# A change to a kernel

A Trainium2 kernel in raw Bass. Each change is traced through the code before it is run; then its result is given, and at the end why.

## The inputs

The reference program's inputs, by name, type and shape:

~~~text
x: float32 [128, 64, 256]
adj: float32 [64, 64]
L0_gnn_W1: float32 [512, 256]
L0_gnn_b1: float32 [512]
L0_gnn_g1: float32 [512]
L0_gnn_be1: float32 [512]
L0_gnn_W2: float32 [256, 512]
L0_gnn_b2: float32 [256]
L0_gnn_g2: float32 [256]
L0_gnn_be2: float32 [256]
L1_gnn_Wc: float32 [256, 256]
L1_gnn_bc: float32 [256]
L1_gnn_g1: float32 [256]
L1_gnn_be1: float32 [256]
L1_gnn_Wq: float32 [256, 256]
L1_gnn_Wk: float32 [256, 256]
L1_gnn_Wv: float32 [256, 256]
L1_gnn_Wo: float32 [256, 256]
L1_gnn_bo: float32 [256]
L1_gnn_g2: float32 [256]
L1_gnn_be2: float32 [256]
L1_gnn_W1: float32 [256, 512]
L1_gnn_b1: float32 [512]
L1_gnn_W2: float32 [512, 256]
L1_gnn_b2: float32 [256]
L1_gnn_g3: float32 [256]
L1_gnn_be3: float32 [256]
L2_gnn_Wg0: float32 [256, 256]
L2_gnn_bg0: float32 [256]
L2_gnn_Wg1: float32 [256, 256]
L2_gnn_bg1: float32 [256]
L2_gnn_Wih: float32 [4, 1024, 256]
L2_gnn_Whh: float32 [4, 1024, 256]
L2_gnn_bih: float32 [4, 1024]
L2_gnn_bhh: float32 [4, 1024]
L3_gnn_W: float32 [256, 256]
L3_gnn_a: float32 [512, 1]
~~~

## The kernel

This version passes the check below. Parts that the changes do not touch are left out, as marked.

~~~python
import itertools
from contextlib import ExitStack
import concourse.bass as bass
from concourse import mybir
F32 = mybir.dt.float32
F16 = mybir.dt.float16
ALU = mybir.AluOpType
ACT = mybir.ActivationFunctionType
AX = mybir.AxisListType
P = 128
BATCH, NODES, DIM = 128, 64, 256
HID = 2 * DIM
# ... lines 13 to 17 left out
HT = HID // P
TILE = 512
# ... lines 20 to 22 left out
STREAMS = 2
ROUNDS = TILES // STREAMS
BANKS = 4
# ... lines 26 to 331 left out
def build(nc, x, adj, adj_t, wpack, w3t, cols, rows, out):
    ctx = ExitStack()
    with ctx:
        def sb(name, shape, dt=F32):
            return ctx.enter_context(nc.sbuf_tensor(name, shape, dt))
        def sem(name):
            return ctx.enter_context(nc.semaphore(name))
# ... lines 339 to 362 left out
        hl_a = [sb(f"hl_a_{s}", [P, 2, KT, TILE], F16) for s in range(STREAMS)]
# ... lines 364 to 377 left out
        ps = [ctx.enter_context(nc.psum_tensor(f"ps_{s}", [P, BANKS, 512], F32)) for s in range(STREAMS)]
# ... lines 379 to 385 left out
            at, width = W_AT[name]
            a = at + k * width + c0
            return w_hi[:, a:a + n], w_lo[:, a:a + n]
        def vec(name, m):
            return col[:, C_AT[name][0] + m:C_AT[name][0] + m + 1]
        def vecs(name):
            a, n = C_AT[name]
            return col[:, a:a + n]
        def row_of(name):
            return row[:, ROWS.index(name), :].unsqueeze(1).broadcast_to([P, BLK, DIM])
        def product(o, l, r, first, last):
            nc.tensor.matmul(o, l[0], r[0], start=first, stop=False, skip_group_check=True)
            nc.tensor.matmul(o, l[0], r[1], start=False, stop=False, skip_group_check=True)
            return nc.tensor.matmul(o, l[1], r[0], start=False, stop=last, skip_group_check=True)
        def quarters(to, of, matrix):
            for f in range(KT):
                for c in (slice(0, P // 2), slice(P // 2, P)):
                    for batch in range(P // NODES):
                        n = slice(batch * NODES, (batch + 1) * NODES)
                        mm = nc.tensor.matmul(to(f, batch)[c, :], of(f)[n, c], matrix[n, n], start=True, stop=True)
            return mm
        def keep_clock(bank, count):
            for j in range(count):
                nc.tensor.matmul(bank, w_hi[:, 0:P], w_hi[:, 0:512], start=True, stop=True, skip_group_check=True)
        def zeros_like(ap):
            z = zero[:, 0:1]
            while len(z.shape) < len(ap.shape):
                z = z.unsqueeze(1)
            return z.broadcast_to(list(ap.shape))
        def by_token(s, b):
            return ps[s][:, b:b + 2, :].rearrange("p b (c f) -> p (b c) f", f=DIM)
        def by_feature(s, b):
            return ps[s][:, b:b + KT, :]
        h_in = [sems(f"h_in_{i}") for i in range(2)]
        x3_in = sems("x3_in")
        used = []
        with ExitStack() as pctx:
            def psem(name):
                used.append(pctx.enter_context(nc.semaphore(name)))
                return used[-1]
            def psems(name):
                return [psem(f"{name}_{s}") for s in range(STREAMS)]
            zeroed = psem("zeroed")
            adj_in = psem("adj_in")
            vec_in = psem("vec_in")
            row_in = psem("row_in")
            w_in = [psem(f"w_in_{b}") for b in range(STAGES)]
            unit_hi = psem("unit_hi")
            unit_lo = psem("unit_lo")
            ident_ok = psem("ident_ok")
            step = psem("step")
            rows_ok = psem("rows_ok")
            inv_ok = psem("inv_ok")
            begun = psem("square_begun")
            set_ok = psem("set_ok")
            pow_ok = psem("pow_ok")
            gcn_ps = psem("gcn_ps")
            sq_ps = psem("sq_ps")
            sq_ready = psem("sq_ready")
            x_in, agg_ps, agg_hi, agg_lo, hid_ps, hid_out, hid_stats, hid_stored = (
                psems(n) for n in ("p1_x_in", "agg_ps", "agg_hi", "agg_lo", "hid_ps", "hid_out", "hid_stats", "hid_stored"))
            bn_step, bn_pow = psem("bn1_step"), psem("bn1_pow")
            hid = [pool_mem[s][:, 0:HT * TILE].rearrange("p (m n) -> p m n", m=HT) for s in range(STREAMS)]
            stage = [pool_mem[b][:, HT * TILE:HT * TILE + UNIT] for b in range(STAGES)]
            first_hid = [pool_mem[s][:, HT * TILE:2 * HT * TILE].rearrange("p (m n) -> p m n", m=HT)
                         for s in range(STREAMS)]
            w3t_sb = t[0]
            ones = x1[0][:, 0, 0:P]
            scaled = x1[0][:, 1, 0:P]
            sym = x1[0][0:NODES, 2, 0:NODES]
            powr = x1[0][0:NODES, 3, 0:NODES]
            junk = x1[1][0:NODES, 0, 0:NODES]
            junk_full = x1[1][:, 1, 0:P]
            scaled_row = xb[1][:, :, :]
            tr_part = setup[0:NODES, 0:1]
            inv_tr = setup[0:NODES, 1:2]
            lam_part = setup[0:NODES, 2:4]
            rsum, csum, diag, deg, dinv = (setup[:, 8 + j:9 + j] for j in range(5))
            lam_r, lam_c = setup[:, 13:14], setup[:, 14:15]
            lam_v = setup[:, 16:18]
# ... lines 466 to 472 stand in the diff
                return buf.rearrange('p k (b c n) -> p (k b) c n', c=P // NODES, n=NODES)
            hid_bank = [[2, 3, 0, 1], [2, 0, 1, 2]]
            block = pctx.enter_context(nc.Block())
            @block.sync
            def _(sp):
                sp.wait_ge(zeroed, 2)
                for b in range(2):
                    d = slice(b * NODES, (b + 1) * NODES)
                    sp.dma_start(a_bd[d, d], adj).then_inc(adj_in, 16)
                    sp.dma_start(at_bd[d, d], adj_t).then_inc(adj_in, 16)
                for s in range(STREAMS):
                    sp.dma_start(xa[s][:, :, :], x_tiles[1, s]).then_inc(x_in[s], 16)
                sp.dma_start(stage[0], wpack[:, 0:UNIT]).then_inc(w_in[0], 16)
                sp.dma_start(col[:, :], cols).then_inc(vec_in, 16)
                sp.dma_start(stage[1], wpack[:, UNIT:2 * UNIT]).then_inc(w_in[1], 16)
                sp.dma_start(w3t_sb[:, 0:KT, :], w3t).then_inc(vec_in, 16)
                sp.dma_start(row[:, :, :], rows.partition_broadcast(P)).then_inc(row_in, 16)
                def store(s, n):
                    sp.wait_ge(hid_out[s], n * HT + 1)
                    sp.dma_start(h_tiles[bass.ds(n, 1), s].rearrange("o p m n -> (o p) m n"), hid[s])\
                        .then_inc(hid_stored[s], 16)
                def load_unit(r, b):
                    sp.wait_ge(unit_lo, r * STAGES + b - (STAGES - 1))
                    sp.dma_start(stage[b], wpack[:, bass.ds(r * (STAGES * UNIT) + b * UNIT, UNIT)]).then_inc(w_in[b], 16)
                def load_x(s, r, tile):
# ... lines 498 to 512 stand in the diff
                for s in range(STREAMS):
                    sp.wait_ge(unit_lo, UNITS)
                    sp.wait_ge(hid_stored[s], 17)
                    sp.dma_start(first_hid[s], h_tiles[1, s]).then_inc(h_in[1][s], 16)
                for s in range(STREAMS):
                    sp.wait_ge(hid_stored[s], 16 * (ROUNDS - 1) + 1)
            @block.gpsimd
            def _(pool):
                nc.gpsimd.memset(a_bd[:, :], 0.0).then_inc(zeroed, 1)
                nc.gpsimd.memset(at_bd[:, :], 0.0).then_inc(zeroed, 1)
                nc.gpsimd.memset(ident[:, :], 0.0).then_inc(ident_ok, 1)
                nc.gpsimd.memset(ones, 1.0).then_inc(ident_ok, 1)
                nc.gpsimd.memset(nhalf[:, :], -0.5).then_inc(ident_ok, 1)
                nc.gpsimd.memset(zero[:, :], 0.0).then_inc(ident_ok, 1)
                pool.wait_ge(ident_ok, 4)
                nc.gpsimd.memset(sums[:, :], 0.0)
                nc.gpsimd.memset(gbias[:, :, :], 0.0)
                for s in range(STREAMS):
                    nc.gpsimd.memset(stats[s][:, :, 6:8], 0.0)
                    nc.gpsimd.memset(stats[s][:, :, 8:9], DIM * EPS)
                nc.gpsimd.affine_select(out=ident[:, :], in_=ident[:, :], compare_op=ALU.not_equal, fill=1.0, base=0,
                                        pattern=[[-1, P]], channel_multiplier=1).then_inc(ident_ok, 1)
                pool.wait_ge(step, 5)
                nc.gpsimd.tensor_tensor(dinv, deg, nhalf[:, 0:1], ALU.pow).then_inc(pow_ok, 1)
                pool.wait_ge(adj_in, 64)
                nc.gpsimd.tensor_scalar(mask3[:, :], a_bd[:, :], 0.0, MASK_L3, ALU.is_equal, ALU.mult).then_inc(set_ok, 1)
                done = 1
                for b in range(P // NODES):
                    d = slice(b * NODES, (b + 1) * NODES)
                    for twice in range(2):
                        pool.wait_ge(set_ok, done)
                        nc.gpsimd.tensor_scalar(mask1[d, twice * NODES:(twice + 1) * NODES], a_bd[d, d], 0.0, MASK_L1,
                                                ALU.is_le, ALU.mult).then_inc(set_ok, 1)
                        done += 1
                pool.wait_ge(set_ok, done)
                pool.wait_ge(vec_in, 32)
                nc.gpsimd.tensor_tensor(lstm_b[:, :], vecs("bih"), vecs("bhh"), ALU.add).then_inc(set_ok, 1)
                pool.wait_ge(set_ok, done + 1)
                for g in (GATE_I, GATE_F, GATE_O):
                    part = lstm_b[:, :].rearrange("p (w g k) -> p w g k", g=4, k=KT)[:, :, g, :]
                    half = nc.gpsimd.tensor_scalar(part, part, 0.5, None, ALU.mult)
                half.then_inc(set_ok, 1)
                pool.wait_ge(set_ok, done + 2)
                pool.wait_ge(row_in, 16)
                g0 = ROWS.index("bg0")
                nc.gpsimd.tensor_scalar(scaled_row[:, 2:4, :], row[:, g0:g0 + 2, :], WSCALE, None, ALU.mult).then_inc(set_ok, 1)
                done += 3
                pool.wait_ge(set_ok, done)
                for p in (0, 32, 64):
                    one = slice(p, p + 1)
                    nc.gpsimd.tensor_copy(gbias[one, :, :], scaled_row[one, 2:4, :]).then_inc(set_ok, 1)
                    done += 1
                    pool.wait_ge(set_ok, done)
                one = slice(64, 65)
                nc.gpsimd.tensor_tensor(gbias[one, :, :], scaled_row[one, 2:4, :], gbias[one, :, :], ALU.subtract)                    .then_inc(set_ok, 1)
                pool.wait_ge(set_ok, done + 1)
                pool.wait_ge(bn_step, 2 * HT + 1)
                nc.gpsimd.tensor_tensor(small[:, 24:24 + HT], small[:, 16:16 + HT], nhalf[:, 0:HT], ALU.pow)\
                    .then_inc(bn_pow, 1)
            @block.scalar
            def _(act):
                act.wait_ge(ident_ok, 5)
                for s in range(STREAMS):
                    nc.scalar.activation(small[:, 40 + s:41 + s], ident[:, 0:1], ACT.Copy).then_inc(hid_out[s], 1)
                def unit_high(r, b):
                    act.wait_ge(w_in[b], r * 16 + 16)
                    nc.scalar.activation(w_hi[:, bass.ds(r * (STAGES * UNIT) + b * UNIT, UNIT)], stage[b], ACT.Copy,
                                         scale=WSCALE).then_inc(unit_hi, 1)
# ... lines 581 to 593 stand in the diff
                    part = slice(j * P, (j + 1) * P)
                    nc.scalar.copy(sums[0:1, part], SUMS[0:1, :])
                    nc.scalar.copy(sums[64:65, part], SUMS[64:65, :])
                    nc.scalar.copy(sums[32:33, part], SUMS[32:33, :]).then_inc(rows_ok, 1)
# ... lines 598 to 612 stand in the diff
                pe.wait_ge(ident_ok, 5)
                nc.tensor.transpose(GCN, scaled, ident[:, :])
                nc.tensor.matmul(SUMS, ones, at_bd[:, :], start=True, stop=True).then_inc(gcn_ps, 1)
                def square(j, which):
                    pe.wait_ge(sq_ready, j * 3 + 2 + which)
                    pe.sem_inc(begun, 1)
                    if which == 0:
                        nc.tensor.matmul(TR, ones[0:NODES, :], tr_part, start=True, stop=True)
                    nc.tensor.matmul(SQ, powr, powr, start=True, stop=True).then_inc(sq_ps, 1)
                def aggregate(s, n):
                    pe.wait_ge(x_in[s], n * 16)
                    pe.wait_ge(hid_out[s], n * HT - HT + 1)
                    pe.sem_inc(begun, 1)
                    for b in range(BLK):
                        mm = quarters(lambda f, batch: ps[s][:, batch, (f * BLK + b) * NODES:(f * BLK + b + 1) * NODES],
                                      lambda f: xa[s][:, b, f * P:(f + 1) * P], gcn_t)
                    mm.then_inc(agg_ps[s], 1)
                def hidden(s, n, ms):
                    agg = hl_a[s]
                    for m in ms:
                        if m == 0:
                            pe.wait_ge(agg_lo[s], n)
                        if hid_bank[s][m] in hid_bank[s][:m]:
                            pe.wait_ge(hid_out[s], n * HT - HT + 2)
                        for k in range(KT):
                            mm = product(ps[s][:, hid_bank[s][m], :], weight("l0_w1", k, m * P, P),
# ... lines 639 to 655 stand in the diff
                for half in range(2):
                    for kt in range(KT):
                        for ot in range(KT):
                            nc.tensor.matmul(WA[:, half * KT + kt:half * KT + kt + 1], w3t_sb[:, ot, kt * P:(kt + 1) * P],
                                             vec("a", half * KT + ot), start=(ot == 0), stop=(ot == KT - 1))
                hidden(1, ROUNDS, range(HT))
                pe.wait_ge(hid_out[0], ROUNDS * HT + 1)
                keep_clock(ps[0][:, 2, :], 19)
            @block.vector
            def _(dve):
                for s in range(STREAMS):
                    nc.vector.memset(small[:, 42 + s:43 + s], 0.0).then_inc(hid_stats[s], 1)
                    nc.vector.memset(small[:, 44 + s:45 + s], 0.0).then_inc(hid_stored[s], 1)
                    nc.vector.memset(small[:, 46 + s:47 + s], 0.0).then_inc(h_in[0][s], 16)
                def unit_low(r, b):
                    part = bass.ds(r * (STAGES * UNIT) + b * UNIT, UNIT)
# ... lines 672 to 677 stand in the diff
                nc.vector.reduce_sum(csum, at_bd[:, :], axis=AX.X).then_inc(step, 1)
                nc.vector.tensor_tensor_reduce(junk_full, a_bd[:, :], ident[:, :], 1.0, 0.0, ALU.mult, ALU.add,
                                               diag).then_inc(step, 1)
                dve.wait_ge(step, 3)
                nc.vector.scalar_tensor_tensor(deg, rsum, 1.0, csum, ALU.add, ALU.add).then_inc(step, 1)
                dve.wait_ge(step, 4)
                nc.vector.tensor_tensor(deg, deg, diag, ALU.subtract).then_inc(step, 1)
                dve.wait_ge(pow_ok, 1)
                nc.vector.tensor_tensor(junk_full, a_bd[:, :], ident[:, :], ALU.add).then_inc(sq_ready, 1)
                dve.wait_ge(sq_ready, 1)
# ... lines 688 to 693 stand in the diff
                nc.vector.tensor_scalar(sym, sym, 0.5, None, ALU.mult).then_inc(step, 1)
                dve.wait_ge(step, 9)
                nc.vector.tensor_copy(powr, sym).then_inc(step, 1)
                dve.wait_ge(step, 10)
                nc.vector.tensor_tensor_reduce(junk, powr, powr, 1.0, 0.0, ALU.mult, ALU.add, tr_part)\
                    .then_inc(sq_ready, 1)
                dve.wait_ge(rows_ok, HALF)
                for j in range(HALF):
                    part = slice(j * P, (j + 1) * P)
                    nc.vector.tensor_tensor(sums[32:33, part], SUMS[32:33, :], sums[32:33, part], ALU.subtract)
                unit_low(0, 1)
                def square(j, which):
                    dve.wait_ge(sq_ps, j * 2 + which + 1)
                    if which == 0:
                        nc.vector.reciprocal(inv_tr, TR[0:NODES, :]).then_inc(inv_ok, 1)
                        dve.wait_ge(inv_ok, j + 1)
                        nc.vector.tensor_scalar(powr, SQ, inv_tr, None, ALU.mult).then_inc(sq_ready, 1)
                    else:
                        nc.vector.tensor_copy(powr, SQ).then_inc(sq_ready, 1)
# ... lines 713 to 722 stand in the diff
                        st = nc.vector.bn_stats(bnst1[:, m, bass.ds(r * STREAMS + s, 1), :]
                                                .rearrange("p o c -> p (o c)"), hid[s][:, m, :])
                    if HT - 1 in ms:
# ... lines 726 to 747 stand in the diff
                    dve.wait_ge(hid_out[1], (ROUNDS - 1) * HT + m + 2)
                    nc.vector.bn_stats(bnst1[:, m, TILES - 1, :], hid[1][:, m, :]).then_inc(bn_step, 1)
                    dve.wait_ge(bn_step, 2 * m + 1)
                    nc.vector.bn_aggr(small[:, 2 * m:2 * m + 2], bnst1[:, m, :, :].rearrange("p t c -> p (t c)"))\
                        .then_inc(bn_step, 1)
                m_v = small[:, 0:2 * HT].rearrange("p (m c) -> p m c", c=2)
                dve.wait_ge(bn_step, 2 * HT)
                nc.vector.tensor_scalar(small[:, 16:16 + HT], m_v[:, :, 1], EPS, None, ALU.add).then_inc(bn_step, 1)
                dve.wait_ge(bn_pow, 1)
                nc.vector.tensor_tensor(bn1[:, 0, :], vecs("g1"), small[:, 24:24 + HT], ALU.mult).then_inc(bn_step, 1)
                dve.wait_ge(bn_step, 2 * HT + 2)
                nc.vector.tensor_tensor(small[:, 32:32 + HT], m_v[:, :, 0], bn1[:, 0, :], ALU.mult).then_inc(bn_step, 1)
                dve.wait_ge(bn_step, 2 * HT + 3)
                nc.vector.tensor_tensor(bn1[:, 1, :], vecs("be1"), small[:, 32:32 + HT], ALU.subtract).then_inc(bn_step, 1)
        with ExitStack() as pctx:
            aff_act, aff_dve, rel_hi, rel_lo, o_ps, o_out, o_stats, o_stored = (
                sems(n) for n in ("aff_act", "aff_dve", "rel_hi", "rel_lo", "o_ps", "o_out", "o_stats", "o_stored"))
            hid = [hid, first_hid]
            hl = [[hl_a[s], hl_b[s]] for s in range(STREAMS)]
            bn_step = sem("bn2_step")
            bn_pow = sem("bn2_pow")
            set2_ok = sem("set2_ok")
            block = pctx.enter_context(nc.Block())
            @block.sync
            def _(sp):
                for done in used:
                    sp.sem_clear(done)
                def store(s, n):
                    sp.wait_ge(o_out[s], n * KT + 1)
                    sp.dma_start(o_tiles[bass.ds(n - 1, 1), s].rearrange("o p m n -> (o p) m n"), act_in[s][:, :, :])\
                        .then_inc(o_stored[s], 16)
                with sp.Fori(1, ROUNDS // 2) as r:
                    for i in range(2):
                        for s in range(STREAMS):
                            sp.wait_ge(rel_lo[s], (r * 2 + i - 1) * HT)
                            sp.dma_start(hid[i][s], h_tiles[bass.ds(r * 2 + i, 1), s].rearrange("o p m n -> (o p) m n"))\
                                .then_inc(h_in[i][s], 16)
                        for s in range(STREAMS):
                            store(s, r * 2 + i - 1)
                for s in range(STREAMS):
                    sp.dma_start(xa[s][:, :, :], x_tiles[ROUNDS - 1, s]).then_inc(x3_in[s], 16)
                for s in range(STREAMS):
                    store(s, ROUNDS - 1)
                for s in range(STREAMS):
                    sp.wait_ge(o_stored[s], 16 * (ROUNDS - 1) + 1)
            @block.scalar
            def _(act):
                def affine(s, r, i):
                    act.wait_ge(h_in[i][s], r * 16 + 16)
                    nc.scalar.activation(hid[i][s][:, 0, :], hid[i][s][:, 0, :], ACT.Identity, bias=bn1[:, 1, 0:1],
                                         scale=bn1[:, 0, 0:1]).then_inc(aff_act[s], 1)
                def high(s, r, i):
                    act.wait_ge(o_ps[s], r * 2 + i + 1)
                    for m in range(HT):
                        if m == 0:
                            act.wait_ge(aff_act[s], r * 2 + i + 1)
                        else:
                            act.wait_ge(aff_dve[s], (r * 2 + i) * (HT - 1) + m)
                        nc.scalar.activation(hl[s][m // KT][:, 0, m % KT, :], hid[i][s][:, m, :], ACT.Relu)\
                            .then_inc(rel_hi[s], 1)
                def out_bias(s, n):
                    act.wait_ge(o_ps[s], n + 1)
                    act.wait_ge(o_stored[s], n * 16 - 15)
                    act.wait_ge(o_stats[s], n)
                    for m in range(KT):
                        nc.scalar.activation(act_in[s][:, m, :], ps[s][:, m, :], ACT.Identity, bias=vec("b2", m),
                                             scale=UNSCALE).then_inc(o_out[s], 1)
                for s in range(STREAMS):
                    nc.scalar.activation(small[:, 40 + s:41 + s], ident[:, 0:1], ACT.Copy).then_inc(o_out[s], 1)
                affine(0, 0, 0)
                affine(1, 0, 0)
                high(0, 0, 0)
                affine(0, 0, 1)
                high(1, 0, 0)
                with act.Fori(0, ROUNDS // 2 - 1) as r:
                    affine(1, r, 1)
                    high(0, r, 1)
                    out_bias(0, r * 2 + 1)
                    affine(0, r + 1, 0)
                    high(1, r, 1)
# ... lines 828 to 846 left out
            def _(dve):
# ... lines 848 to 856 left out
                def low(s, r, i):
                    for m in range(HT):
                        dve.wait_ge(rel_hi[s], (r * 2 + i) * HT + m + 1)
                        nc.vector.scalar_tensor_tensor(hl[s][m // KT][:, 1, m % KT, :], hid[i][s][:, m, :], 0.0,
                                                       hl[s][m // KT][:, 0, m % KT, :], ALU.max, ALU.subtract)\
# ... lines 862 to 873 left out
                with dve.Fori(0, ROUNDS // 2 - 1) as r:
# ... lines 875 to 899 left out
                nc.vector.tensor_tensor(w3a[:, 1, :, DIM:DIM + 2], wa_by_k, w3a[:, 0, :, DIM:DIM + 2], ALU.subtract)
# ... lines 901 to 908 left out
                nc.vector.scalar_tensor_tensor(cheb_t[:, :], at_bd[:, :], lam_c, ident[:, :], ALU.mult, ALU.subtract)
# ... lines 910 to 925 left out
                nc.vector.tensor_tensor(bn2[:, 1, :], vecs("be2"), small[:, 32:32 + KT], ALU.subtract).then_inc(bn_step, 1)
            @block.tensor
            def _(pe):
                def second(s, n):
                    pe.wait_ge(o_out[s], n * KT - KT + 1)
                    for k in range(HT):
                        pe.wait_ge(rel_lo[s], n * HT - (HT - 1 - k))
                        half = hl[s][k // KT]
                        for m in range(KT):
                            mm = product(ps[s][:, m, :], weight("l0_w2", k, m * P, P),
                                         (half[:, 0, k % KT, :], half[:, 1, k % KT, :]), k == 0, k == HT - 1)
                    mm.then_inc(o_ps[s], 1)
                keep_clock(ps[0][:, 2, :], 13)
                with pe.Fori(0, ROUNDS) as r:
                    for s in range(STREAMS):
                        second(s, r + 1)
                keep_clock(ps[0][:, 2, :], 24)
        with ExitStack() as pctx:
            def psems(name):
                return [pctx.enter_context(nc.semaphore(f"{name}_{s}")) for s in range(STREAMS)]
# ... lines 946 to 997 left out
            FEAT_DST = {"xp": hl_a, "x1": hl_b, "o": hl_a, "x2": hl_b, "m0": hl_a, "m1": hl_b, "h1": hl_a, "xc": hl_b}
# ... lines 999 to 1008 left out
            def gate_place(s, h, g, m, w):
                c = (g in (GATE_G, GATE_O)) * HTOK + m * w
                return ps[s][:, (BANK_B if g in (GATE_F, GATE_O) else BANK_A)[h], c:c + w]
# ... lines 1012 to 1021 left out
            def tok(s, bank):
                return ps[s][:, bank, :].rearrange("p (b f) -> p b f", f=DIM)
            def fea(s, bank):
                return ps[s][:, bank, :].rearrange("p (k n) -> p k n", k=KT)
            def feat(s, h, which):
                if which in MIX_BANK:
                    first, second = MIX_BANK[which][h]
                    return ps[s][:, first:second + 1:second - first, 0:HTOK].rearrange("p c (k b n) -> p k b c n", k=KT, b=HALF)
# ... lines 1030 to 1037 left out
            def scores_of(s, h):
                return ps[s][:, 2 * h:2 * h + PAIRS, 0:HTOK].rearrange("p q (b k) -> p b q k", b=HALF)
# ... lines 1040 to 1066 left out
            pack_hl = {3: hl_b, 4: hl_a}
# ... lines 1068 to 1070 left out
            def gat_bank(s, h, b):
                return ps[s][:, 2 * h + b, :]
# ... lines 1073 to 1080 left out
            def _(sp):
                def load_o(s, tile):
                    sp.dma_start(act_in[s][:, :, :], o_tiles[bass.ds(tile, 1), s].rearrange("o p m n -> (o p) m n"))\
                        .then_inc(o_in[s], 16)
                def load_x(s, tile):
                    sp.dma_start(xa[s][:, :, :], x_tiles[bass.ds(tile, 1), s].rearrange("o p b d -> (o p) b d"))\
                        .then_inc(x_in[s], 16)
                def store(s, n, tile):
                    for h in range(HALVES):
                        sp.wait_ge(*gat_ok.at(s, n, h, "out"))
                    sp.dma_start(out_tiles[bass.ds(tile, 1), s].rearrange("o p b d -> (o p) b d"), xb[s][:, :, :])\
                        .then_inc(out_stored[s], 16)
                def load_next(s, n):
                    for h in range(HALVES):
                        sp.wait_ge(*tok_ps.at(s, n, h, "y"))
                    load_o(s, n - 1)
                    for h in range(HALVES):
                        sp.wait_ge(*ln_step.at(s, n, h, "l1.t1"))
                    load_x(s, n - 1)
                for s in range(STREAMS):
                    load_next(s, 1)
                for s in range(STREAMS):
                    store(s, 1, ROUNDS - 1)
                with sp.Fori(2, ROUNDS) as n:
                    for s in range(STREAMS):
                        load_next(s, n)
                    for s in range(STREAMS):
                        store(s, n, n - 2)
                for s in range(STREAMS):
                    store(s, ROUNDS, ROUNDS - 2)
                for s in range(STREAMS):
                    sp.wait_ge(out_stored[s], 16 * ROUNDS + 1)
            @block.tensor
            def _(pe):
# ... lines 1115 to 1128 left out
                def mix(s, n, h, src, matrix, which, wait_b):
                    banks = MIX_BANK[which][h]
                    pe.sem_inc(begun, 1)
                    for b in range(HALF):
                        wait_b(b)
                        mm = quarters(lambda f, batch: ps[s][:, banks[batch], (f * HALF + b) * NODES:(f * HALF + b + 1) * NODES],
# ... lines 1135 to 1165 left out
                def rows_of(s, h, src, name, ms, out, wait_hi, wait_lo, with_sums=False):
                    hi, lo = (src[:, c, :, tokens(h)] for c in range(2))
                    for j, m in enumerate(ms):
# ... lines 1169 to 1177 left out
                    for j, m in enumerate(ms):
                        for k in range(KT):
                            wait_lo(j + k)
                            mm = nc.tensor.matmul(out[:, j, :], weight(name, k, m * P, P)[0], lo[:, k, :], start=False,
                                                  stop=j == len(ms) - 1 and k == KT - 1, skip_group_check=True)
# ... lines 1183 to 1191 left out
                def conv(s, n, h):
                    dense(s, h, hl_a[s], h * HTOK, "wc", BANK_A[h], *halves_of(s, n, h, "xp")).then_inc(tok_ps.of(s, h), 1)
# ... lines 1194 to 1218 left out
                def turn_probs(s, n, h):
                    pe.wait_ge(*prob_ok.at(s, n, h, "scaled"))
                    for b in range(HALF):
                        for pair in range(PAIRS):
                            c = (b * PAIRS + pair) * P
                            mm = nc.tensor.transpose(ps[s][:, BANK_A[h], c:c + P], prob[s][h][:, b, pair, :], ident[:, :])
                    mm.then_inc(attn_ps.of(s, h), 1)
                def attend(s, n, h):
# ... lines 1227 to 1229 left out
                    for b in range(HALF):
                        for pair in range(PAIRS):
                            for odd in range(2):
                                for batch in range(BATCHES):
# ... lines 1234 to 1236 left out
                                    mm = nc.tensor.matmul(ps[s][d, banks[batch], c:c + NODES],
# ... lines 1238 to 1241 left out
                def attn_out(s, n, h):
                    dense(s, h, hl_a[s], h * HTOK, "wo", BANK_B[h], *halves_of(s, n, h, "o")).then_inc(tok_ps.of(s, h), 1)
# ... lines 1244 to 1261 left out
                def gcn_first(s, n, h):
                    dense(s, h, hl_a[s], h * HTOK, "wg0", BANK_B[h], *halves_of(s, n, h, "m0"), (sums[:, 0:P], gbias[:, 0, :]))\
# ... lines 1264 to 1389 left out
                keep_clock(ps[1][:, 2, :], 6)
# ... lines 1391 to 1393 left out
            def _(act):
# ... lines 1395 to 1428 left out
                def take_probs(s, n, h):
                    act.wait_ge(*attn_ps.at(s, n, h, "probs"))
                    nc.scalar.copy(prob_tr[s][h], ps[s][:, BANK_A[h], :].rearrange("p (b h n) -> p b h n", b=HALF, h=PAIRS))\
# ... lines 1432 to 1476 left out
                def take_wh(s, n, h):
                    at = 8 + (s * HALVES + h) * HALF * 2
                    act.wait_ge(*gat_ps.at(s, n, h, "wh"))
                    nc.scalar.activation(small[:, at:at + 2 * HALF].rearrange("p (b c) -> p b c", b=HALF),
                                         ps[s][:, 2 * h:2 * h + HALF, DIM:DIM + 2], ACT.Copy, scale=-UNSCALE)\
                        .then_inc(gat_ok.of(s, h), 1)
                    nc.scalar.activation(wh[s][h], ps[s][:, 2 * h:2 * h + HALF, 0:DIM], ACT.Copy, scale=UNSCALE)\
# ... lines 1484 to 1545 left out
            def _(dve):
# ... lines 1547 to 1566 left out
                def ln_apply(s, n, h, j, dst):
                    dve.wait_ge(*ln_rstd.at(s, n, h, j))
                    for b in range(h * HALF, (h + 1) * HALF):
                        nc.vector.tensor_scalar(dst[s][:, b, :], t[s][:, b, :], mv[s][:, b, 0:1], rstd[s][:, b:b + 1],
                                                ALU.subtract, ALU.mult).then_inc(ln_out.of(s, h), 1)
                def ln_centre(s, n, h, j):
                    dve.wait_ge(*ln_mv.at(s, n, h, f"{j}.1"))
                    for b in range(h * HALF, (h + 1) * HALF):
                        nc.vector.scalar_tensor_tensor(t[s][:, b, :], t[s][:, b, :], mv[s][:, b, 0:1],
                                                       row[:, ROWS.index(j), :], ALU.subtract, ALU.mult)\
# ... lines 1577 to 1596 left out
                def low(s, n, h, which):
# ... lines 1598 to 1600 left out
                    nc.vector.tensor_tensor(lo, src, hi, ALU.subtract).then_inc(feat_lo.of(s, h), 1)
# ... lines 1602 to 1616 left out
                def mask_scores(s, n, h):
# ... lines 1618 to 1625 left out
                    nc.vector.tensor_tensor(p, p, by_set(smin, s, h), ALU.subtract).then_inc(smax_ok.of(s, h), 1)
# ... lines 1627 to 1644 left out
                def gelu_low(s, n, h):
                    for pair in range(HT // 2):
                        two = slice(2 * pair, 2 * pair + 2)
                        dve.wait_ge(*gelu_hi.at(s, n, h, f"m{2 * pair + 1}"))
                        nc.vector.tensor_tensor(gelu_hl[s][h][:, 1, two, :], gelu[s][h][:, two, :], gelu_hl[s][h][:, 0, two, :],
                                                ALU.subtract).then_inc(gelu_lo.of(s, h), 1)
# ... lines 1651 to 1677 left out
                def cell_out(s, n, h, c):
# ... lines 1679 to 1688 left out
                    if c in SPLIT:
# ... lines 1690 to 1692 left out
                        nc.vector.tensor_tensor(lo, to, hi, ALU.subtract).then_inc(cell_dve.of(s, h), 1)
                def pack_low(s, n, h, p):
                    for step in range(p):
                        src, hi, lo = pack_views(s, h, p, step)
                        dve.wait_ge(*cell_act.at(s, n, h, f"pack{p}.{step}"))
                        nc.vector.tensor_tensor(lo, src, hi, ALU.subtract).then_inc(cell_dve.of(s, h), 1)
# ... lines 1699 to 1814 left out
~~~

## The check

Each version is built for the chip and then run in the instruction-level simulator with its race detector on. The run must end, and the outputs must be finite and agree with the reference within bounds. A version can fail by a data race, a semaphore race, a deadlock, NaN or inf, wrong values, a read of memory that it has not written, or a refusal by the build. The simulator fills memory that was never written with NaN and refuses most reads of bytes that still belong to an earlier tile.

## Change 1, to the kernel above

~~~diff
--- before.py
+++ after.py
@@ -466,7 +466,8 @@
             wa_f = setup[:, 20:20 + 2 * KT]
             spare = ps[1][:, BANKS - 1, :]
             SQ, TR, LAM, WA = spare[0:NODES, 0:NODES], spare[:, 64:65], spare[:, 66:68], spare[:, 72:72 + 2 * KT]
-            GCN, SUMS = (ps[0][:, BANKS - 1, j * P:(j + 1) * P] for j in range(2))
+            GCN = ps[0][:, BANKS - 1, 0:P]
+            SUMS = spare[:, P:2 * P]
             def aggregated(s):
                 return ps[s][:, 0:2, :].rearrange('p c (j n) -> p j c n', n=NODES)
             def by_batch(buf):
@@ -498,15 +499,18 @@
                     sp.wait_ge(agg_ps[s], r)
                     sp.dma_start(xa[s][:, :, :], x_tiles[bass.ds(tile, 1), s].rearrange("o p b d -> (o p) b d"))\
                         .then_inc(x_in[s], 16)
+                load_x(0, 1, 2)
                 for b in range(STAGES):
                     load_unit(1, b)
-                with sp.Fori(1, ROUNDS - 1) as r:
+                load_x(1, 1, 2)
+                with sp.Fori(1, ROUNDS - 2) as r:
                     for s in range(STREAMS):
-                        load_x(s, r, r + 1)
-                    for s in range(STREAMS):
+                        store(s, r)
                         load_unit(r + 1, s)
-                        store(s, r)
-                for s in range(STREAMS):
+                        load_x(s, r + 1, r + 2)
+                for s in range(STREAMS):
+                    store(s, ROUNDS - 2)
+                    load_unit(ROUNDS - 1, s)
                     load_x(s, ROUNDS - 1, 0)
                 for s in range(STREAMS):
                     store(s, ROUNDS - 1)
@@ -581,13 +585,15 @@
                 def agg_high(s, n):
                     act.wait_ge(agg_ps[s], n)
                     nc.scalar.copy(by_batch(hl_a[s][:, 0, :, :]), aggregated(s)).then_inc(agg_hi[s], 1)
-                def hid_bias(s, n):
-                    act.wait_ge(hid_stored[s], n * 16 - 15)
-                    act.wait_ge(hid_stats[s], n)
-                    for m in range(HT):
+                def hid_bias(s, n, ms):
+                    if 0 in ms:
+                        act.wait_ge(hid_stored[s], n * 16 - 15)
+                        act.wait_ge(hid_stats[s], n)
+                    for m in ms:
                         act.wait_ge(hid_ps[s], n * HT - (HT - 1 - m))
                         nc.scalar.activation(hid[s][:, m, :], ps[s][:, hid_bank[s][m], :], ACT.Identity,
                                              bias=vec("b1", m), scale=UNSCALE).then_inc(hid_out[s], 1)
+                agg_high(0, 1)
                 unit_high(0, 0)
                 act.wait_ge(step, 7)
                 for j in range(HALF):
@@ -598,15 +604,18 @@
                 unit_high(0, 1)
                 act.wait_ge(vec_in, 32)
                 with act.Fori(0, ROUNDS - 1) as r:
-                    for s in range(STREAMS):
-                        agg_high(s, r + 1)
-                    for s in range(STREAMS):
-                        unit_high(r + 1, s)
-                        hid_bias(s, r + 1)
-                for s in range(STREAMS):
-                    agg_high(s, ROUNDS)
-                for s in range(STREAMS):
-                    hid_bias(s, ROUNDS)
+                    hid_bias(0, r + 1, range(HT // 2))
+                    agg_high(1, r + 1)
+                    unit_high(r + 1, 0)
+                    hid_bias(0, r + 1, range(HT // 2, HT))
+                    hid_bias(1, r + 1, range(HT // 2))
+                    agg_high(0, r + 2)
+                    unit_high(r + 1, 1)
+                    hid_bias(1, r + 1, range(HT // 2, HT))
+                hid_bias(0, ROUNDS, range(HT // 2))
+                agg_high(1, ROUNDS)
+                hid_bias(0, ROUNDS, range(HT // 2, HT))
+                hid_bias(1, ROUNDS, range(HT))
             @block.tensor
             def _(pe):
                 pe.wait_ge(step, 6)
@@ -639,17 +648,18 @@
                                          (agg[:, 0, k, :], agg[:, 1, k, :]), k == 0, k == KT - 1)
                         mm.then_inc(hid_ps[s], 1)
                 pe.wait_ge(step, 7)
+                aggregate(0, 1)
+                pe.wait_ge(unit_lo, 1)
                 with pe.Fori(0, ROUNDS - 1) as r:
-                    for s in range(STREAMS):
-                        aggregate(s, r + 1)
                     for s in range(STREAMS):
                         hidden(s, r + 1, range(HT // 2))
                         square(r * STREAMS + s, 0)
+                        aggregate(1 - s, r + 1 + s)
                         hidden(s, r + 1, range(HT // 2, HT))
                         square(r * STREAMS + s, 1)
-                for s in range(STREAMS):
-                    aggregate(s, ROUNDS)
-                hidden(0, ROUNDS, range(HT))
+                hidden(0, ROUNDS, range(HT // 2))
+                aggregate(1, ROUNDS)
+                hidden(0, ROUNDS, range(HT // 2, HT))
                 pe.wait_ge(vec_in, 32)
                 pe.wait_ge(sq_ready, 3 * (SQUARINGS // 2) + 3)
                 nc.tensor.matmul(LAM, ones[0:NODES, :], lam_part, start=True, stop=True)
@@ -672,6 +682,10 @@
                     dve.wait_ge(unit_hi, r * STAGES + b + 1)
                     nc.vector.scalar_tensor_tensor(w_lo[:, part], stage[b], WSCALE, w_hi[:, part], ALU.mult,
                                                    ALU.subtract).then_inc(unit_lo, 1)
+                def agg_low(s, n):
+                    dve.wait_ge(agg_hi[s], n)
+                    nc.vector.tensor_tensor(by_batch(hl_a[s][:, 1, :, :]), aggregated(s), by_batch(hl_a[s][:, 0, :, :]), ALU.subtract)\
+                        .then_inc(agg_lo[s], 1)
                 dve.wait_ge(adj_in, 64)
                 dve.wait_ge(ident_ok, 5)
                 nc.vector.reduce_sum(rsum, a_bd[:, :], axis=AX.X).then_inc(step, 1)
@@ -688,6 +702,7 @@
                 nc.vector.tensor_scalar(scaled, junk_full, dinv, None, ALU.mult).then_inc(step, 1)
                 dve.wait_ge(gcn_ps, 1)
                 nc.vector.tensor_scalar(gcn_t[:, :], GCN, dinv, None, ALU.mult).then_inc(step, 1)
+                agg_low(0, 1)
                 unit_low(0, 0)
                 nc.vector.tensor_tensor(sym, a_bd[0:NODES, 0:NODES], at_bd[0:NODES, 0:NODES], ALU.add).then_inc(step, 1)
                 dve.wait_ge(step, 8)
@@ -713,10 +728,6 @@
                         dve.wait_ge(sq_ready, j * 3 + 4)
                         nc.vector.tensor_tensor_reduce(junk, powr, powr, 1.0, 0.0, ALU.mult, ALU.add, tr_part)\
                             .then_inc(sq_ready, 1)
-                def agg_low(s, n):
-                    dve.wait_ge(agg_hi[s], n)
-                    nc.vector.tensor_tensor(by_batch(hl_a[s][:, 1, :, :]), aggregated(s), by_batch(hl_a[s][:, 0, :, :]), ALU.subtract)\
-                        .then_inc(agg_lo[s], 1)
                 def hid_stat(s, r, ms):
                     for m in ms:
                         dve.wait_ge(hid_out[s], r * HT + m + 2)
@@ -726,22 +737,22 @@
                         st.then_inc(hid_stats[s], 1)
                 with dve.Fori(0, ROUNDS - 1) as r:
                     for s in range(STREAMS):
-                        agg_low(s, r + 1)
-                    for s in range(STREAMS):
+                        hid_stat(s, r, range(1))
+                        square(r * STREAMS + s, 0)
+                        hid_stat(s, r, range(1, HT // 2))
+                        agg_low(1 - s, r + 1 + s)
                         unit_low(r + 1, s)
-                        hid_stat(s, r, range(HT // 2))
-                        square(r * STREAMS + s, 0)
+                        square(r * STREAMS + s, 1)
                         hid_stat(s, r, range(HT // 2, HT))
-                        square(r * STREAMS + s, 1)
-                for s in range(STREAMS):
-                    agg_low(s, ROUNDS)
                 dve.wait_ge(sq_ready, 3 * (SQUARINGS // 2) + 2)
                 nc.vector.tensor_tensor_reduce(junk, sym, powr, 1.0, 0.0, ALU.mult, ALU.add, lam_part[:, 0:1])\
                     .then_inc(pow_ok, 1)
                 dve.wait_ge(pow_ok, 2)
                 nc.vector.tensor_tensor_reduce(junk, ident[0:NODES, 0:NODES], powr, 1.0, 0.0, ALU.mult, ALU.add,
                                                lam_part[:, 1:2]).then_inc(sq_ready, 1)
-                hid_stat(0, ROUNDS - 1, range(HT))
+                hid_stat(0, ROUNDS - 1, range(HT // 2))
+                agg_low(1, ROUNDS)
+                hid_stat(0, ROUNDS - 1, range(HT // 2, HT))
                 dve.wait_ge(hid_stats[0], ROUNDS + 1)
                 dve.wait_ge(hid_stats[1], ROUNDS)
                 for m in range(HT):
~~~

### Trace

1. The hunks in order.
- 466: `SUMS` moves from `ps[0]` bank 3, columns 128:256, to `ps[1]` bank 3 (`spare`), columns 128:256. `GCN` stays.
- 498: Sync issues `load_x` one round earlier; the loop ends at `ROUNDS - 2`; the order is store, unit, x. Touches `xa`, `stage`, `hid`.
- 581, 598: `hid_bias` takes `ms`; `agg_high(0, 1)` moves before `unit_high(0, 0)`; the Scalar loop is interleaved.
- 639: `aggregate(0, 1)` and `pe.wait_ge(unit_lo, 1)` stand before the loop; `aggregate(1 - s, r + 1 + s)` stands between the halves of `hidden`.
- 672 to 726: `agg_low` is defined earlier, `agg_low(0, 1)` is called before `unit_low(0, 0)`; the Vector loop is interleaved.

2. Numbers. HT = 4, so half one is m = 0, 1 and half two is m = 2, 3. 128 × 64 tokens over `TILE` 512 give 16 tiles, so `ROUNDS` = 8. `hid_bank[0]` is 2, 3, 0, 1; `hid_bank[1]` is 2, 0, 1, 2. `aggregate(s, n)` writes banks 0 and 1 of `ps[s]`. After round n `hid_out[s]` is 4n + 1.

3. `SUMS` in `spare`. The Tensor engine writes it in setup, `.then_inc(gcn_ps, 1)`. Scalar reads it after `step` 7; Vector reads it after `rows_ok`. Can the first `square` write `TR` and `SQ` into that bank while Vector still reads `SUMS`? `square(0, 0)` waits `sq_ready` 2, and that increment comes before `dve.wait_ge(rows_ok, HALF)` and the subtracts. But `square(0, 0)` follows `hidden(0, 1, ...)` and the new `pe.wait_ge(unit_lo, 1)`, and `unit_low(0, 0)` also precedes the subtracts. So neither wait orders them.

4. Looking closer at step 3. Vector reads `SUMS[32:33, :]`, columns 128:256, partition 32, quadrant 1. The Tensor engine writes `TR` on M = 128 partitions, column 64, and `SQ` on partitions 0:64, columns 0:64: the same bank and quadrant 1, other bytes. The Trainium skill, "PSUM — Partial Sum Buffer", states that two engines on one bank and quadrant collide even on disjoint columns. The waits before `square(0, 0)`: `step` 6, `ident_ok` 5, `step` 7, `x_in[0]`, `hid_out[0]` 1, `unit_lo` 1, `agg_lo[0]` 1, `sq_ready` 2. All Vector increments among them are issued before `dve.wait_ge(rows_ok, HALF)`. None follows the Scalar copies of `SUMS` either: Scalar runs `agg_high(0, 1)`, `unit_high(0, 0)`, then the copies, and `agg_hi[0]` 1 and `unit_hi` 1 come earlier. Lines 20 to 22 and the body of the `hidden` weights are partly left out, but the printed `hidden` has no further wait.

5. Before the change this was closed: `SUMS` lay in `ps[0]` bank 3, written again by m = 1 of `hidden(0, 1)`, behind `agg_lo[0]` 1, which Vector gave after the subtracts. With `agg_low(0, 1)` hoisted that order is gone, hence the move. In the new place there is no byte overlap, yet no wait separates the `TR`/`SQ` writes from the Scalar and Vector reads of bank 3. In time, the Tensor engine has two products of fp16 matmuls before `square(0, 0)`; Vector has four short operations, a wait for the Scalar copies and the subtracts. Overlap is possible, ordering is absent.

6. Weights. Earlier, `agg_lo[0]` 1 followed `unit_low(0, 1)`, so units 0 and 1 were both converted before `hidden`. Now only `unit_lo` 1 is awaited: unit 0, high and low. Does `l0_w1` lie wholly in unit 0? It spans KT × 512 = 1024 columns at KT = 2. `UNIT` and `W_AT` are left out, so this cannot be settled from the printed lines.

7. `GCN`, `ps[0]` bank 3. Vector reads it before `step` 7; m = 1 of `hidden(0, 1)` follows `pe.wait_ge(step, 7)`. `gcn_t` is ready by the same wait.

8. Banks of the streams. `aggregate(1, 1)` waits `hid_out[1]` 1, given at once. `aggregate(0, 2)` waits `hid_out[0]` 5, all four evacuations of round 1, issued by Scalar before `hid_bias(1, 1, ...)`. `aggregate(1, 2)` waits `hid_out[1]` 5, the end of Scalar trip 0. `hidden` overwrites banks 0 and 1 only behind `agg_lo[s]` n. For stream 1, m = 3 reuses bank 2 behind `hid_out[1]` 4n − 2. `agg_high(0, 2)` rewrites `hl_a[0]` behind `agg_ps[0]` 2, whose matmuls follow `hidden(0, 1)`; the Trainium skill, "TensorE: Matmul & The Clock Gate", states matmuls end in program order. These are ordered.

9. Deadlock, trip 0. Tensor: `hidden(0, 1, 0..1)`, `square(0, 0)` needs `sq_ready` 2, given in setup. Vector setup ends with `unit_low(0, 1)`, fed by `unit_high(0, 1)`. Scalar evacuates m = 0, 1; Vector runs `hid_stat`, `square(0, 0)` giving `sq_ready` 3; `aggregate(1, 1)`, `agg_high(1, 1)`, `agg_low(1, 1)`. `unit_high(1, 0)` needs `load_unit(1, 0)`, behind `load_x(0, 1, 2)` (`agg_ps[0]` 1) and `unit_lo` 1. `square(0, 1)` waits 3 and Vector gives 4 and 5. `aggregate(0, 2)` needs `x_in[0]` 32, loaded early. `unit_high(1, 1)` needs `unit_lo` 2. No cycle.

10. Trip 1 and the last. Sync: `load_x(1, 1, 2)` after `agg_ps[1]` 1; `store(0, 1)` at `hid_out[0]` 5; `load_unit(2, 0)` at `unit_lo` 3; `load_x(0, 2, 3)` at `agg_ps[0]` 2; `store(1, 1)` at `hid_out[1]` 5. Scalar needs `hid_stored[0]` 17 for round 2, given by the first store. Tiles run 1, 2, up to 7, then 0; units reach 7; stores 1 to 7, as before. `aggregate(0, 8)` in trip 6 needs `load_x(0, 7, 0)`, behind `store(0, 6)` and `unit_lo` 13, both from trip 5; `aggregate(1, 8)` likewise needs only earlier events. Each DMA semaphore has one transfer in flight, since each load waits for the consumer of the last.

11. `SQ` in the loop. Vector and Tensor accesses to `spare` stay chained through `sq_ps` and `sq_ready`, with counts 3j + 2, 3j + 3, 3j + 4 intact. The closing `stage` reuse by `first_hid` keeps `unit_lo` at `UNITS`.

12. Weighing. The loops close on their waits and counts. Two places stay open. The layout of `l0_w1` against unit 0 is unseen. The printed lines show the reads of `SUMS` by Scalar and Vector in `ps[1]` bank 3 unordered against the `TR` and `SQ` matmuls of `square(0, 0)` in the same bank and quadrants, on every schedule as a missing order, though on different bytes. The forecast is a PSUM bank conflict reported at the first `square`.

Verdict before the run: it fails with a data race (chance of passing: 42 in 100).

### Result

The version failed with a data race.

~~~text
PsumBankConflict: PSUM bank conflict (core 0): PE WRITE(ps_1) and the earlier Activation READ(ps_1) both use PSUM bank 7, partitions 0-31, and nothing orders them: the earlier instruction is Activation instruction #8 and engine PE is only synchronized with Activation instructions through #4.
Prior Instruction I-215 : ACT TensorCopy out=[dt.float16@sums_set+128:[[256, 1], [1, 128]]] in=[dt.float32@ps_1_set+1664:[[2048, 1], [1, 128]]] 
Current Instruction I-379 :  PE Matmult out=[dt.float32@ps_1_set+1600:[[2048, 128], [1, 1]]] in=[dt.float32@setup_set:[[32, 64], [1, 1]], dt.float32@x1_0_set:[[1024, 64], [1, 128]]] start_tensor_calc=True stop_tensor_calc=True tile_size=(64, 128) tile_position=(0, 0) 
~~~

## Trying a fix

Step 4 found this. The PE WRITE at `ps_1` element 1600 is `TR` (1536 + 64); the Activation READ at 1664 is the `SUMS[0:1, :]` copy for j = 1, instruction #8, while PE knows Activation only through #4. `unit_lo` 2 follows all copies and subtracts; 1 does not.

~~~diff
--- before.py
+++ after.py
@@ -650,5 +650,5 @@
                 pe.wait_ge(step, 7)
                 aggregate(0, 1)
-                pe.wait_ge(unit_lo, 1)
+                pe.wait_ge(unit_lo, 2)
                 with pe.Fori(0, ROUNDS - 1) as r:
                     for s in range(STREAMS):
~~~

Vector issues `unit_low(0, 1)` after `rows_ok` and both `SUMS` subtracts, so `unit_lo` 2 places the Scalar and Vector reads before `TR` and `SQ`. It also covers `l0_w1` if it reaches unit 1. The feeding `unit_high(0, 1)` and `agg_low(0, 1)` need only setup and `aggregate(0, 1)`, which precedes the wait, so no cycle forms. The remaining risk is a fault in the interleaved loops or left-out lines that this conflict hid. Chance of passing: 88 in 100.

The patched version passed the check.

The pass confirms that `unit_lo` 2 orders the `SUMS` reads before `square(0, 0)`; it was not run on a chip. The patch cures the fault with more order than this fault needs. It gives up the overlap of `hidden(0, 1, range(HT // 2))` with the copies, the subtracts and `unit_low(0, 1)`. The wait could stand before `square(0, 0)`, or the setup reduce that gives `sq_ready` 2 could follow the subtracts. With `pe.wait_ge(unit_lo, 1)` kept before the loop, either would serve if `l0_w1` lies wholly in unit 0, which rests on left-out lines.

## Why change 1 failed

The deciding rule, in the Trainium skill, "PSUM — Partial Sum Buffer", is that two engines on one bank and quadrant must be ordered, even on disjoint columns. Before the change, `agg_lo[0]` 1, given after the subtracts, protected the reads of `SUMS`.

By that page, a chip raises `PSUM_COLLISION` when such accesses collide in time, and the reader can get wrong data, near the edge of the overlap even without the error.

The trace in hindsight. Step 4 decided it: it listed the waits before `square(0, 0)` and showed that none follows the Scalar copies of `SUMS`.

Step 5 is false in "two products of fp16 matmuls": two values of m times KT = 2 give four `product` calls, twelve matmuls. Step 10 is false in "Each DMA semaphore has one transfer in flight": `adj_in` takes four transfers and `vec_in` two, each awaited at its total.

The doubt of step 6 about `l0_w1` and unit 0 rested on left-out lines. The passing run does not settle it, since the patched version waits for `unit_lo` 2 before the first `hidden`. `ROUNDS` = 8, KT = 2 and `STAGES` = 2 were inferred, the definitions of `TILES`, `KT` and `STAGES` being left out.

To carry over. When a PSUM region moves into a bank that holds other regions, list every engine's accesses to that bank and quadrant, disjoint columns included, and for each pair of accesses from different engines, reads against reads included, find the wait that orders them; here it is the wait that puts the next matmul after the last read of the moved region.
